# A change to a kernel

A Trainium2 kernel in raw Bass. Each change is traced through the code before it is run; then its result is given, and at the end why.

## The inputs

From the reference program:

~~~python
kernel_name = 'mk_adaln_attn_ffn_d2_seqx_r4_9964f8'
~~~

The reference program's inputs, by name, type and shape:

~~~text
x: float32 [2, 1024, 256]
cond_64: float32 [2, 64]
fside_16xSxS_0: float32 [16, 1024, 1024]
mask_BxS_bk0: bool [2, 1024]
mask_BxS_bf1: bool [2, 1024]
L0_cond_wt: float32 [8, 256]
L0_cond_wg: float32 [8, 64]
L0_cond_w_gate: float32 [8, 256, 128]
L0_cond_w_up: float32 [8, 256, 128]
L0_cond_w_down: float32 [8, 128, 256]
L0_cond_sw_gate: float32 [256, 256]
L0_cond_sw_up: float32 [256, 256]
L0_cond_sw_down: float32 [256, 256]
L0_attn_Wq: float32 [256, 256]
L0_attn_Wkv: float32 [256, 512]
L0_attn_Wo: float32 [256, 256]
L0_cond2_g_in: float32 [256]
L0_cond2_null_attn_bias: float32 [16]
L0_cond2_Wq: float32 [256, 1024]
L0_cond2_Wkv: float32 [256, 128]
L0_cond2_Wo: float32 [1024, 256]
L0_cond2_g_out: float32 [256]
L0_ffn_w1: float32 [1024, 256]
L0_ffn_conv_w: float32 [1024, 1, 3]
L0_ffn_conv_b: float32 [1024]
L0_ffn_w2: float32 [256, 1024]
L1_cond_g_norm: float32 [256]
L1_cond_Wq: float32 [256, 1024]
L1_cond_Wkv: float32 [256, 128]
L1_cond_q_scale: float32 [64]
L1_cond_k_scale: float32 [64]
L1_cond_null_attn_bias: float32 [16]
L1_cond_w0: float32 [1, 256]
L1_cond_b0: float32 [256]
L1_cond_g0: float32 [256]
L1_cond_w1: float32 [256, 256]
L1_cond_b1: float32 [256]
L1_cond_g1: float32 [256]
L1_cond_w2: float32 [256, 16]
L1_cond_b2: float32 [16]
L1_cond_Wout: float32 [1024, 256]
L1_cond_g_out: float32 [256]
L1_attn_Wq: float32 [256, 128]
L1_attn_Wk: float32 [256, 128]
L1_attn_Wv: float32 [256, 128]
L1_attn_Wo: float32 [128, 256]
L1_cond2_g_in: float32 [256]
L1_cond2_null_attn_bias: float32 [16]
L1_cond2_Wq: float32 [256, 1024]
L1_cond2_Wkv: float32 [256, 128]
L1_cond2_Wo: float32 [1024, 256]
L1_cond2_g_out: float32 [256]
L1_ffn_Wr: float32 [256, 8]
L1_ffn_W1: float32 [8, 256, 1024]
L1_ffn_b1: float32 [8, 1024]
L1_ffn_W2: float32 [8, 1024, 256]
L1_ffn_b2: float32 [8, 256]
~~~

## The kernel

This version passes the check below. Parts that the changes do not touch are left out, as marked.

~~~python
from contextlib import ExitStack, contextmanager
import numpy as np
import concourse.bass as bass
from concourse import mybir
F32 = mybir.dt.float32
BF16 = mybir.dt.bfloat16
U32 = mybir.dt.uint32
I32 = mybir.dt.int32
U8 = mybir.dt.uint8
F32R = mybir.dt.float32r
ALU = mybir.AluOpType
ACT = mybir.ActivationFunctionType
AX = mybir.AxisListType
P = 128
# ... lines 15 to 43 left out
def turn_tensor(nc, pe, m, src, turned, freed, ready=None, tiles_ready=1, n_tiles=NT):
    for g in range(n_tiles // 4):
        if ready is not None:
            pe.wait_ge(ready, tiles_ready * (g + 1))
        for c in range(DC):
# ... lines 49 to 51 left out
            for t in range(4):
                last = nc.tensor.transpose(m.T[c][:, t * P:(t + 1) * P],
                                           src[:, 4 * g + t, c * P:(c + 1) * P], m.ident[:, :])
# ... lines 55 to 115 left out
def stage_setup(nc, m, d):
    loaded, made = m.sem("setup_loaded"), m.sem("setup_made")
    with nc.Block() as block:
# ... lines 119 to 123 left out
        def _(pool):
            nc.gpsimd.memset(m.ident[:, :], 0.0).then_inc(made, 1)
            nc.gpsimd.memset(m.ones[:, :], 1.0).then_inc(made, 1)
            pool.wait_ge(made, 2)
            nc.gpsimd.affine_select(out=m.ident[:, :], in_=m.ident[:, :], compare_op=ALU.not_equal, fill=1.0,
                                    base=0, pattern=[[-1, P]], channel_multiplier=1).then_inc(made, 1)
            pool.wait_ge(made, 3)
            nc.gpsimd.tensor_copy(m.identb[:, :], m.ident[:, :]).then_inc(made, 1)
def route_vector(nc, dve, m, k, logits, scale, tiny, E, sem, exped):
# ... lines 133 to 137 left out
    wide = [P, NT, E]
    step(nc.vector.tensor_scalar(k.l[:, :, :], logits, scale, None, ALU.mult))
    step(nc.vector.tensor_reduce(k.mx[:, :], k.l[:, :, :], AX.X, ALU.max))
    step(nc.vector.tensor_tensor(k.l[:, :, :], k.l[:, :, :], k.mx[:, :].unsqueeze(2).broadcast_to(wide),
# ... lines 142 to 145 left out
    step(nc.vector.tensor_tensor(k.l[:, :, :], k.l[:, :, :], k.mx[:, :].unsqueeze(2).broadcast_to(wide),
                                 ALU.mult))
    for t in range(NT):
        last = nc.vector.max(k.top[:, t, :], k.l[:, t, :])
    step(last)
    for t in range(NT):
        last = nc.vector.max_index(k.idx[:, t, :], k.top[:, t, :], k.l[:, t, :])
# ... lines 153 to 157 left out
    step(nc.vector.tensor_tensor(k.w2[:, :, :], k.top[:, :, 0:2],
                                 k.mx[:, :].unsqueeze(2).broadcast_to([P, NT, 2]), ALU.mult))
    number = k.iota[:, 0:E].unsqueeze(1).broadcast_to(wide)
    for c, hot in enumerate((k.l, k.hot)):
        step(nc.vector.tensor_tensor(hot[:, :, :], number, k.idxf[:, :, c:c + 1].broadcast_to(wide), ALU.is_equal))
        step(nc.vector.tensor_tensor(hot[:, :, :], hot[:, :, :], k.w2[:, :, c:c + 1].broadcast_to(wide), ALU.mult))
# ... lines 164 to 182 left out
def stage_moe0(nc, m, d):
    E, EA = 8, 10
# ... lines 185 to 209 left out
    with nc.Block() as block:
# ... lines 211 to 239 left out
        def _(dve):
            dve.wait_ge(small, 48)
            nc.vector.tensor_copy(gb[:, :, :], g[:, :].unsqueeze(2).broadcast_to([64, B, P])).then_inc(g_wide, 1)
# ... lines 243 to 320 left out
def plan(units, heads, per_head, ahead, first, last):
    R, U = heads * per_head, len(units)
    end = U if last or not ahead else U + 2
# ... lines 324 to 335 left out
    for n, blocks in enumerate(blocks_of):
# ... lines 337 to 344 left out
        for kb in range(blocks):
# ... lines 346 to 355 left out
            if kb == 0:
                steps.append(("den", n))
# ... lines 358 to 373 left out
def stage_attention(nc, m, d, a):
    H, PH, U = a.heads, a.per_head, len(a.units)
# ... lines 376 to 387 left out
    qk, added, exped, turned, by_a, by_d, null_arg, null_exp, den, inv, wide, spread, spread_sb, done, pick, pick_pool = (
        m.sem(f"{n_}_{s}") for s in ("qk", "added", "exped", "turned", "copied_act", "copied_dve", "null_arg",
                                     "null_exp", "den", "inv", "inv_wide", "spread", "spread_sb", "done", "pick", "pick_pool"))
# ... lines 391 to 401 left out
    RB = [m.sb(f"{n_}_rb{i}", [P, PH, P], F32, at + i * 1024) for i in range(2)]
    RS = m.sb(f"{n_}_rs", [P, PH * P], F32, at + 2048)
    at += 2048 + 1024
    tiny = [m.sb(f"{n_}_{s}{i}", [P, R], F32, at + 64 * q + 32 * i)
            for q, s in enumerate(("negm", "rsum", "nulla", "nulle", "dn", "rinv")) for i in range(2)]
    negm, rsum, nulla, nulle, dn, rinv = (tiny[2 * q:2 * q + 2] for q in range(6))
# ... lines 408 to 450 left out
    with nc.Block() as block:
# ... lines 452 to 456 left out
        def _(pool):
            def run(it, steps):
# ... lines 459 to 462 left out
                for step in steps:
# ... lines 464 to 468 left out
                    if step[0] == "den":
                        n = step[1]
                        pool.wait_ge(inv, it * U + n + 1)
                        if before(it, n):
                            pool.wait_ge(spread, it * U + n - 1)
                        if a.iters > 1:
                            hold(nc.gpsimd, pick_pool)
                        nc.gpsimd.tensor_copy(RB[n % 2][:, :, :].rearrange("p s (h w) -> p s h w", h=H),
                                              rinv[n % 2][:, :].rearrange("p (h s) -> p s h", s=PH).unsqueeze(3)
                                              .broadcast_to([P, PH, H, W])).then_inc(wide, 1)
# ... lines 479 to 484 left out
        def _(pe):
            def attend(it, n, kb, c):
# ... lines 487 to 495 left out
                if kb == q0 + PH - 1:
                    pe.wait_ge(wide, it * U + n + 1)
                    for s in range(PH):
                        last = nc.tensor.transpose(m.O[n % 2][:, 256 + s * P:256 + (s + 1) * P], RB[n % 2][:, s, :],
                                                   m.ident[:, :])
                    last.then_inc(spread, 1)
            def run(it, steps):
                if not a.ahead:
                    a.tensor_first(pe, it)
                for step in steps:
# ... lines 506 to 521 left out
                    elif step[0] == "chunk":
# ... lines 523 to 527 left out
                        for r in range(R):
                            if blk(n, r)[2] >= kb:
                                last = nc.tensor.transpose(m.T[c % 2][:, r * P:(r + 1) * P],
                                                           Pr[n % 2][r][:, kb * P:(kb + 1) * P], m.ident[:, :])
# ... lines 532 to 538 left out
        def _(act):
            def run(it, steps):
                if not a.ahead:
                    a.scalar_first(act, it)
                for step in steps:
# ... lines 544 to 563 left out
                    elif step[0] == "fin":
                        n = step[1]
                        act.wait_ge(spread, it * U + n + 1)
# ... lines 567 to 571 left out
        def _(dve):
            def run(it, steps):
                if not a.ahead:
                    a.vector_first(dve, it)
                for step in steps:
# ... lines 577 to 602 left out
                    elif step[0] == "den":
# ... lines 604 to 606 left out
                        if a.null:
                            dve.wait_ge(null_exp, it * U + n + 1)
                            nc.vector.tensor_tensor(dn[n % 2][:, :], rsum[n % 2][:, :], nulle[n % 2][:, :],
                                                    ALU.add).then_inc(den, 1)
                            dve.wait_ge(den, it * U + n + 1)
                            total = dn[n % 2]
                        if before(it, n):
                            dve.wait_ge(wide, it * U + n - 1)
                        nc.vector.reciprocal(rinv[n % 2][:, :], total[:, :]).then_inc(inv, 1)
# ... lines 616 to 622 left out
def stage_project_norm(nc, m, name, proj, src, dst, xt, g_row, g_ready, at, also=None, more=None):
# ... lines 624 to 629 left out
    with nc.Block() as block:
# ... lines 631 to 635 left out
        def _(pe):
            def turn(g):
                pe.wait_ge(finished, 4 * per_tile * (g + 1))
                for c in range(DC):
# ... lines 640 to 642 left out
                    for t in range(4):
                        last = nc.tensor.transpose(m.T[c][:, t * P:(t + 1) * P], dst[:, 4 * g + t, c * P:(c + 1) * P], m.ident[:, :])
# ... lines 645 to 731 left out
def attn0_order(units):
# ... lines 733 to 747 left out
    for u in range(units):
        queue = maxima(u + 1) if u + 1 < units else []
        given = taken = 0
        for G in range(2):
            for kb in range(4 * G + 4):
# ... lines 753 to 760 left out
                for step in due:
                    steps.append(step)
                    if step[0] == "den":
                        late.append(("spread", step[1]))
                if waiting is not None:
                    steps.append(("attend",) + waiting)
                    if waiting[2] == 4 * waiting[1] + 3:
                        steps.append(("save", 2 * waiting[0] + waiting[1]))
                        late.append(("den", 2 * waiting[0] + waiting[1]))
                waiting = (u, G, kb)
        steps += queue
    last = 2 * units - 1
    return steps + [("attend",) + waiting] + late + [("save", last), ("den", last), ("spread", last)]
def stage_attn0(nc, m, d):
    H, G4, HD, W, VS = 16, 4, 16, 32, 20
# ... lines 776 to 791 left out
    RB = [m.sb(f"attn0_rb{i}", [P, 4, P], F32, at + i * 2048) for i in range(2)]
# ... lines 793 to 801 left out
    rinv = [m.sb(f"attn0_rinv{i}", [P, 16], F32, at + 128 + i * 64) for i in range(2)]
# ... lines 803 to 813 left out
    slots = [s for s in steps if s[0] in ("max", "turn", "den", "spread")]
# ... lines 815 to 822 left out
    with nc.Block() as block:
# ... lines 824 to 872 left out
        def _(pool):
# ... lines 874 to 889 left out
            for step in steps:
                if step[0] == "den":
                    gi = step[1]
                    pool.wait_ge(inverted, gi + 1)
                    if gi >= 2:
                        pool.wait_ge(made, slot_of[("spread", gi - 2)] + 1)
                    nc.gpsimd.tensor_copy(RB[gi % 2][:, :, :].rearrange("p b (h w) -> p b h w", w=W),
                                          rinv[gi % 2][:, :].rearrange("p (b h) -> p b h", h=G4).unsqueeze(3)
                                          .broadcast_to([P, 4, G4, W])).then_inc(widened, 1)
        @block.tensor
        def _(pe):
# ... lines 901 to 932 left out
            for step in steps:
# ... lines 934 to 947 left out
                elif step[0] == "turn":
# ... lines 949 to 951 left out
                    nc.tensor.transpose(out[0:16, 0:P], mx[G][:, :], m.ident[:, :]).then_inc(made, 1)
# ... lines 953 to 976 left out
                elif step[0] == "den":
# ... lines 978 to 980 left out
                    for qb in range(4):
                        last = nc.tensor.matmul(out[:, qb * G4:(qb + 1) * G4], OS[gi % 2][:, qb * P:(qb + 1) * P],
                                                m.ident[:, HD::W], start=True, stop=True)
                    last.then_inc(made, 1)
                elif step[0] == "spread":
# ... lines 986 to 988 left out
                    for qb in range(4):
                        last = nc.tensor.transpose(out[:, qb * P:(qb + 1) * P], RB[gi % 2][:, qb, :], m.ident[:, :])
# ... lines 991 to 1010 left out
        def _(dve):
            nc.vector.tensor_copy(r(unit[:, :]), m.ident[:, :]).then_inc(constants, 1)
# ... lines 1013 to 1038 left out
            for step in steps:
                if step[0] not in ("max", "turn", "den", "spread"):
# ... lines 1041 to 1064 left out
                elif step[0] == "den":
# ... lines 1066 to 1068 left out
                    nc.vector.reciprocal(rinv[gi % 2][:, :], src[:, 0:16]).then_inc(inverted, 1)
                    dve.wait_ge(inverted, gi + 1)
                    hold(nc.vector, used)
                elif step[0] == "spread":
                    gi = step[1]
                    u, G = divmod(gi, 2)
                    tokens = u % B * S + G * GRP
                    nc.vector.tensor_tensor(OT[:, u // B, tokens:tokens + GRP], OS[gi % 2][:, :], src[:, 0:GRP],
                                            ALU.mult).then_inc(normed, 1)
                    dve.wait_ge(normed, gi + 1)
                    hold(nc.vector, used)
HEADS, HD = 16, 64
PAIRS = HEADS // 2
SIDE_AT = [sum((q + 1) * P for q in range(qb)) for qb in range(QB + 1)]
MQA_UNITS = [(pair, b, q0) for pair in range(PAIRS) for b in range(B) for q0 in range(0, QB, 2)]
PAIR_UNITS = B * QB // 2
Q_CUTS = 8
Q_SLOTS = 4
PT_SLOTS = 6
ROW_RING = 70
ROWS_AHEAD = 44
SMALL = 4
def mqa_ring():
    places, need, live, at = {}, {}, [], 0
    for u, (_, _, q0) in enumerate(MQA_UNITS):
        for r in range(4):
            n = q0 + r % 2 + 1
            if at + n > ROW_RING:
                at = 0
            over = [x for x in live if x[0] < at + n and at < x[0] + x[1]]
            need[u, r] = max([x[2] for x in over], default=-1)
            live = [x for x in live if x not in over] + [(at, n, u)]
            places[u, r] = at
            at += n
    return places, need
def mqa_order():
    places, need = mqa_ring()
    rows = [(u, r) for u in range(len(MQA_UNITS)) for r in range(4)]
    steps, spreads, waiting = [], [], []
    ahead, finished, chunk, n_groups = 0, -1, 0, 0
    def place(limit, most):
        nonlocal ahead
        exps = []
        while rows and len(exps) < most and need[rows[0]] <= finished:
            blocks = MQA_UNITS[rows[0][0]][2] + rows[0][1] % 2 + 1
            if ahead + blocks > limit:
                break
            ahead += blocks
            steps.append(("row",) + rows[0])
            exps.append(("exp",) + rows.pop(0))
        steps.extend(exps)
    def attend(c):
        steps.append(("attend",) + c)
        if c[1] == MQA_UNITS[c[0]][2] + 1:
            if spreads and spreads[0][1] == c[0]:
                steps.append(("spread", spreads.pop(0)[1]))
            steps.append(("out", c[0]))
    place(ROWS_AHEAD, len(rows))
    for u, (_, _, q0) in enumerate(MQA_UNITS):
        for g in range(0, q0 + 2, 2):
            if g == 0:
                steps.append(("null", u))
            for kb in (g, g + 1):
                steps.append(("turn", u, kb, chunk))
                waiting.append((u, kb, chunk))
                chunk += 1
                ahead -= 4 if kb <= q0 else 2
            if g == 0:
                steps.append(("den", u))
                spreads.append((n_groups, u))
            if g == q0:
                finished = u
            place(ROWS_AHEAD, 2)
            if spreads and n_groups - spreads[0][0] >= 2:
                steps.append(("spread", spreads.pop(0)[1]))
            while len(waiting) > 4:
                attend(waiting.pop(0))
            place(ROWS_AHEAD, len(rows))
            n_groups += 1
    for c in waiting:
        attend(c)
    return steps
def stage_mqa_queries(nc, m, d, name, q):
    Q1, K1, KW, K2, V, W0, SA, null_t, nk = q.Q1, q.K1, q.KW, q.K2, q.V, q.W0, q.SA, q.null_t, q.nk
    cut, wkv, wq_all, wn, nv, nv_row, nv_wide, NB, mask = q.cut, q.wkv, q.wq_all, q.wn, q.nv, q.nv_row, q.nv_wide, q.NB, q.mask
    stored, loaded, load_queries = q.stored, q.loaded, q.load_queries
    keyed, k_taken, valued, v_taken, cut_k = (m.sem(f"{name}_{s}") for s in ("keyed", "k_taken", "valued", "v_taken", "k_cut"))
    nulled, null_made, null_taken, null_turned, k_cleared = (m.sem(f"{name}_{s}") for s in (
        "nulled", "null_made", "null_taken", "null_turned", "k_cleared"))
    q_made, q_high, q_low = (m.sem(f"{name}_{s}") for s in ("q_made", "q_high", "q_low"))
    NULLED = 1
    NULL_READY = NULLED + 2
    JOBS = PAIRS * NG
    null_bank = m.T[1][:, 0:NT * HEADS].rearrange("p (t h) -> p t h", t=NT)
    with nc.Block() as block:
        @block.sync
        def _(sp):
            first = {7: 0, 11: 2}
            for j in range(JOBS):
                pair, g = divmod(j, NG)
                sp.wait_ge(q_low, j + 1)
                sp.dma_start(d["mqa_q"][:, pair * P:(pair + 1) * P, g * GRP:(g + 1) * GRP].rearrange("a p n -> p a n"),
                             cut[j % Q_CUTS][:, :, :]).then_inc(stored[j % Q_CUTS], 16)
                if j in first:
                    load_queries(sp, first[j])
                    load_queries(sp, first[j] + 1)
        @block.gpsimd
        def _(pool):
            nc.gpsimd.memset(K1[HD:P, :], 0.0).then_inc(k_cleared, 1)
        @block.tensor
        def _(pe):
            def project(j):
                pair, g = divmod(j, NG)
                if j < 4:
                    pe.wait_ge(k_taken, j + 1)
                else:
                    pe.wait_ge(q_low, j - 3)
                for c in range(DC):
                    last = nc.tensor.matmul(m.SH[j % 4], wq_all[:, c, pair * P:(pair + 1) * P], m.XT[:, c, g * GRP:(g + 1) * GRP],
                                            start=(c == 0), stop=(c == DC - 1))
                last.then_inc(q_made, 1)
            pe.wait_ge(loaded, q.n_loads)
            for g in range(NG):
                for c in range(DC):
                    last = nc.tensor.matmul(m.SH[g][0:HD, :], wkv[:, c, 0:HD], m.XT[:, c, g * GRP:(g + 1) * GRP],
                                            start=(c == 0), stop=(c == DC - 1))
                last.then_inc(keyed, 1)
            for t in range(NT):
                if t >= 2:
                    pe.wait_ge(v_taken, t - 1)
                for c in range(DC):
                    last = nc.tensor.matmul(m.O[t % 2][:, 0:HD], m.XT[:, c, t * P:(t + 1) * P], wkv[:, c, HD:2 * HD],
                                            start=(c == 0), stop=(c == DC - 1))
                last.then_inc(valued, 1)
            pe.wait_ge(v_taken, NT)
            def null_scores(g):
                if g == 0:
                    pe.wait_ge(nulled, NULL_READY)
                else:
                    pe.wait_ge(null_taken, g)
                for c in range(DC):
                    last = nc.tensor.matmul(m.T[0][0:HEADS, :], W0[:, c, :], m.XT[:, c, g * GRP:(g + 1) * GRP],
                                            start=(c == 0), stop=(c == DC - 1))
# ... lines 1212 to 1217 left out
            for t in range(NT):
                last = nc.tensor.matmul(null_bank[:, t, :], null_t[:, t * P:(t + 1) * P], m.ident[0:HEADS, 0:HEADS],
# ... lines 1220 to 1235 left out
        def _(dve):
# ... lines 1237 to 1239 left out
            for i in range(Q_SLOTS):
                nc.vector.tensor_copy(r32(Q1[i][HD:P, :, :]).rearrange("p h (s q) -> p (h s) q", q=P),
                                      m.ones[HD:P, :].unsqueeze(1).broadcast_to([HD, 4, P]))
# ... lines 1243 to 1248 left out
            nc.vector.tensor_tensor(wn[:, :, :], wq_all[:, :, :].rearrange("p c (h w) -> p (c h) w", w=HD),
                                    nk[:, :].unsqueeze(1).broadcast_to([P, DC * HEADS, HD]), ALU.mult).then_inc(nulled, 1)
# ... lines 1251 to 1275 left out
def stage_mqa_cosine(nc, m, d, name, q):
    K1, KW, K2, V, W0, SA, null_t, nk, cut = q.K1, q.KW, q.K2, q.V, q.W0, q.SA, q.null_t, q.nk, q.cut
    wide = HEADS * HD
    r = m.R
    sq = [m.sb(f"{name}_q_sq{i}", [P, wide], F32, r + i * 4096) for i in range(2)]
    unit = [m.sb(f"{name}_q_unit{i}", [P, wide], F32, r + 8192 + i * 4096) for i in range(2)]
# ... lines 1282 to 1301 left out
    with nc.Block() as block:
# ... lines 1303 to 1314 left out
        def _(pool):
# ... lines 1316 to 1318 left out
            nc.gpsimd.tensor_tensor(q.wn[:, :, :], q.wq_all[:, :, :].rearrange("p c (h w) -> p (c h) w", w=HD),
                                    nk[:, :].unsqueeze(1).broadcast_to([P, DC * HEADS, HD]), ALU.mult).then_inc(gained, 1)
        @block.tensor
        def _(pe):
# ... lines 1323 to 1330 left out
            def turn_queries(t):
# ... lines 1332 to 1335 left out
                for pair in range(PAIRS):
                    last = nc.tensor.transpose(m.T2[:, pair * P:(pair + 1) * P], unit[t % 2][:, pair * P:(pair + 1) * P], m.ident[:, :])
                last.then_inc(turned, 1)
            def turn_keys(g):
# ... lines 1340 to 1344 left out
                for t in range(4):
                    last = nc.tensor.transpose(m.O[g % 2][0:HD, t * P:(t + 1) * P], k_rows[:, 4 * g + t, :], m.ident[:, :])
# ... lines 1347 to 1373 left out
            for t in range(NT):
                last = nc.tensor.matmul(null_bank[:, t, :], null_t[:, t * P:(t + 1) * P], m.ident[0:HEADS, 0:HEADS],
# ... lines 1376 to 1421 left out
        def _(dve):
# ... lines 1423 to 1445 left out
            nc.vector.tensor_tensor(k_rows[:, :, :], k_rows[:, :, :], k_inv[:, :].unsqueeze(2).broadcast_to([P, NT, HD]),
# ... lines 1447 to 1450 left out
            def unite(t):
# ... lines 1452 to 1458 left out
                nc.vector.tensor_tensor(heads(unit[t % 2][:, :]), heads(m.S[t % 2][:, :]),
                                        q_inv[:, t, :].unsqueeze(2).broadcast_to(per_head), ALU.mult).then_inc(united, 1)
# ... lines 1461 to 1464 left out
            for t in range(NT):
# ... lines 1466 to 1475 left out
                if t == 1:
                    for i in range(Q_SLOTS):
                        nc.vector.tensor_copy(r32(q.Q1[i][HD:P, :, :]).rearrange("p h (s q) -> p (h s) q", q=P),
                                              m.ones[HD:P, :].unsqueeze(1).broadcast_to([HD, 4, P]))
# ... lines 1480 to 1488 left out
            nc.vector.scalar_tensor_tensor(SA[:, :, :], SA[:, :, :], -1.0, nb_row[:, :].unsqueeze(1).broadcast_to([P, NT, HEADS]),
# ... lines 1490 to 1597 left out
    q.SA = SA
    q.null_t = null_t
    q.nk = nk
    q.cut = cut
    q.wkv = wkv
    q.wq_all = wq_all
    q.wn = wn
    q.nv = nv
    q.nv_row = nv_row
    q.nv_wide = nv_wide
    q.NB = NB
    q.mask = mask
    q.stored = stored
    q.loaded = loaded
    q.load_queries = load_queries
    q.ks_row = ks_row
    q.qs_row = qs_row
    q.nk2 = nk2
    q.tiny = tiny
    q.qs = qs
    q.ks = ks
    q.n_loads, q.null_bias = n_loads[0], w.null_bias
    if cosine:
        stage_mqa_cosine(nc, m, d, name, q)
    else:
        stage_mqa_queries(nc, m, d, name, q)
    a = Parts()
    a.n_cuts = n_cuts
    a.Q1 = Q1
    a.Q2 = Q2
    a.K1 = K1
    a.K2 = K2
    a.V = V
    a.SA = SA
    a.side = side
    a.toep = toep
    a.loop_at = loop_at
    a.q_in = q_in
    a.stored = stored
    a.side_loaded = side_loaded
    a.toep_loaded = toep_loaded
    a.load_queries = load_queries
    a.load_side = load_side
    a.load_toep = load_toep
    a.w_out = m.sb(name + "_wo", [P, PAIRS, D], F32, loop_at + 12288)
    a.load_out = lambda sp: sp.dma_start(a.w_out[:, :, :], w.wo.rearrange("(c p) d -> p c d", p=P)).then_inc(wo_loaded, 16)
    stage_mqa_loop(nc, m, d, name, cosine, a)
    proj, row = Parts(), Parts()
    row.nv_wide = nv_wide
    row.out = m.sb(name + "_null_row", [P, D], F32, loop_at + 20480)
    proj.n_chunks, proj.w, proj.heads, proj.row, proj.loaded = PAIRS, a.w_out, m.OT, row, (wo_loaded, 16)
    stage_project_norm(nc, m, name + "_post", proj, m.Y, m.Y, m.XT, g_out, (loaded, 16), loop_at + 21504,
                       also=w.prefetch, more=w.more)
def stage_mqa_loop(nc, m, d, name, cosine, a):
    U = len(MQA_UNITS)
    steps = mqa_order()
    turns = [m.T[0], m.T[1], m.O[1]]
    sums = [m.O[0]]
    TN, ON = len(turns), len(sums)
    slots = [s for s in steps if s[0] in ("turn", "spread")]
    slot_of = {s: i for i, s in enumerate(slots)}
    row_of = {s[1:]: i for i, s in enumerate(s for s in steps if s[0] == "row")}
    chunks = sum(q0 + 2 for _, _, q0 in MQA_UNITS)
    last_chunk = [sum(q0 + 2 for _, _, q0 in MQA_UNITS[:u + 1]) for u in range(U)]
    at = a.loop_at
    places, _ = mqa_ring()
    ring = m.sb(name + "_p", [P, ROW_RING * P], F32, at)
    at += ROW_RING * P * 4
    PT = [m.sb(f"{name}_pt{i}", [P, 4 * P], F32, m.XTAT + i * 2048) for i in range(PT_SLOTS)]
    RS = [m.sb(f"{name}_rs{i}", [P, 2 * P], F32, m.XTAT + 2048 * PT_SLOTS + i * 1024) for i in range(2)]
    RB = [m.sb(f"{name}_rb{i}", [P, 2, P], F32, m.XTAT + 2048 * PT_SLOTS + 2048 + i * 1024) for i in range(2)]
    small = [m.sb(f"{name}_{s}", [P, SMALL, 4], F32, at + 16 * SMALL * q)
             for q, s in enumerate(("negm", "rsum", "nulla", "nulle", "dn", "rinv"))]
    negm, rsum, nulla, nulle, dn, rinv = ([t[:, i, :] for i in range(SMALL)] for t in small)
    qk, added, exped, turned, by_act, by_dve, attended, null_arg, null_exp, den, inv, wide, spread, spread_sb, done = (
        m.sem(f"{name}_{s}") for s in ("qk", "added", "exped", "turned", "copied_act", "copied_dve", "attended", "null_arg",
                                       "null_exp", "den", "inv", "inv_wide", "spread", "spread_sb", "done"))
    side_masked = [m.sem(f"{name}_side_masked{g}") for g in range(4)]
    def block_of(u, r):
        pair, b, q0 = MQA_UNITS[u]
        return r // 2, b, q0 + r % 2
    def probs(u, r, lo, hi):
        return ring[:, (places[u, r] + lo) * P:(places[u, r] + hi) * P]
    def live(u, kb):
        return max(0, kb - MQA_UNITS[u][2])
    def on_act(c):
        return c % 2 == 0
    def copied(engine, c):
        engine.wait_ge(by_act if on_act(c) else by_dve, c // 2 + 1)
    def slot_free(pe, step):
        k = slot_of[step] - TN
        if k >= 0 and slots[k][0] == "turn":
            copied(pe, slots[k][3])
        elif k >= 0:
            pe.wait_ge(spread_sb, slots[k][1] + 1)
        return turns[slot_of[step] % TN]
    def slot_bank(step):
        return turns[slot_of[step] % TN]
    def copy_views(step):
        _, u, kb, c = step
        cut = lambda x: x.rearrange("p (h s q) -> p h s q", s=2, q=P)[:, :, live(u, kb):2, :]
        return cut(PT[c % PT_SLOTS][:, :]), cut(slot_bank(step)[:, :])
    def toep_back(u, h, L):
        cols = a.toep[MQA_UNITS[u][0] % 2][h][:, 0:L]
        return bass.AP(cols.tensor, cols.offset + L - 1, [cols.ap[0], [-1, L]])
    with nc.Block() as block:
        @block.sync
        def _(sp):
            if cosine:
                for i in range(a.n_cuts):
                    sp.wait_ge(a.stored[i], 32 * (NT // a.n_cuts))
                a.load_toep(sp, 0)
                a.load_toep(sp, 1)
            for u, (pair, b, q0) in enumerate(MQA_UNITS):
                n = u % PAIR_UNITS
                sp.wait_ge(added, 4 * (u + 1))
                if u + Q_SLOTS < U:
                    a.load_queries(sp, u + Q_SLOTS)
                if not cosine and n >= 4 and pair + 1 < PAIRS:
                    a.load_side(sp, pair + 1, n - 4)
                if cosine and n == PAIR_UNITS - 1 and pair + 2 < PAIRS:
                    a.load_toep(sp, pair + 2)
            sp.wait_ge(turned, last_chunk[U - 2])
            a.load_out(sp)
        @block.gpsimd
        def _(pool):
            def mask_side(pair, g):
                pool.wait_ge(a.side_loaded[g], (pair + 1) * 64)
                for h in range(2):
                    for q in (2 * g, 2 * g + 1):
                        block_ = a.side[h][:, SIDE_AT[q + 1] - P:SIDE_AT[q + 1]]
                        last = nc.gpsimd.affine_select(out=block_, in_=block_, compare_op=ALU.is_ge, fill=FAR, base=0,
                                                       pattern=[[-1, P]], channel_multiplier=1)
                last.then_inc(side_masked[g], 1)
            if not cosine:
                for g in range(4):
                    mask_side(0, g)
            for step in steps:
                if step[0] == "row" and step[2] == 0 and not cosine:
                    pair, n = divmod(step[1], PAIR_UNITS)
                    if n < 2 and pair > 0:
                        mask_side(pair, n + 2)
                    if n >= 6 and pair + 1 < PAIRS:
                        mask_side(pair + 1, n - 6)
                if step[0] == "den":
                    u = step[1]
                    pool.wait_ge(inv, u + 1)
                    if u >= 2:
                        pool.wait_ge(spread, u - 1)
                    nc.gpsimd.tensor_copy(RB[u % 2][:, :, :].rearrange("p s (h w) -> p s h w", h=2),
                                          rinv[u % SMALL][:, :].rearrange("p (h s) -> p s h", s=2).unsqueeze(3)
                                          .broadcast_to([P, 2, 2, HD])).then_inc(wide, 1)
        @block.tensor
        def _(pe):
            c32 = lambda x: x.bitcast(F32R)
            for step in steps:
                if step[0] == "row":
                    _, u, r = step
                    h, b, q = block_of(u, r)
                    k, i, s = row_of[(u, r)], u % Q_SLOTS, r % 2
                    if r == 0:
                        pe.wait_ge(a.q_in[i], 48 * (u // Q_SLOTS + 1))
                    if k >= 2:
                        pe.wait_ge(added, k - 1)
                    L = (q + 1) * P
                    for lo in range(0, L, 512):
                        hi = min(lo + 512, L)
                        keys = slice(b * S + lo, b * S + hi)
                        nc.tensor.matmul(m.S[k % 2][:, lo:hi], c32(a.Q1[i][:, h, s * P:(s + 1) * P]), c32(a.K1[:, keys]),
                                         start=True, stop=False)
                        last = nc.tensor.matmul(m.S[k % 2][:, lo:hi], c32(a.Q2[i][:, h, s * P:(s + 1) * P]), c32(a.K2[:, keys]),
                                                start=False, stop=True)
                    last.then_inc(qk, 1)
                elif step[0] == "turn":
                    _, u, kb, c = step
                    if kb == 0:
                        pe.wait_ge(exped, 4 * (u + 1))
                    out = slot_free(pe, step)
                    for r in range(4):
                        if block_of(u, r)[2] >= kb:
                            last = nc.tensor.transpose(out[:, r * P:(r + 1) * P], probs(u, r, kb, kb + 1), m.ident[:, :])
                    last.then_inc(turned, 1)
                elif step[0] == "attend":
                    _, u, kb, c = step
                    pair, b, q0 = MQA_UNITS[u]
                    copied(pe, c)
                    if kb == 0 and u >= ON:
                        pe.wait_ge(done, u - ON + 1)
                    s0 = live(u, kb)
                    for h in range(2):
                        last = nc.tensor.matmul(sums[u % ON][h * HD:(h + 1) * HD, s0 * P:2 * P], a.V[:, b * QB + kb, :],
                                                PT[c % PT_SLOTS][:, (2 * h + s0) * P:(h + 1) * 2 * P],
                                                start=(kb == 0), stop=(kb == q0 + 1))
                    last.then_inc(attended, 1)
                elif step[0] == "spread":
                    u = step[1]
                    out = slot_free(pe, step)
                    pe.wait_ge(wide, u + 1)
                    for s in range(2):
                        last = nc.tensor.transpose(out[:, s * P:(s + 1) * P], RB[u % 2][:, s, :], m.ident[:, :])
                    last.then_inc(spread, 1)
        @block.scalar
        def _(act):
            for step in steps:
                if step[0] == "exp":
                    _, u, r = step
                    p = probs(u, r, 0, block_of(u, r)[2] + 1)
                    act.wait_ge(added, row_of[(u, r)] + 1)
                    nc.scalar.activation(p, p, ACT.Exp, bias=negm[u % SMALL][:, r:r + 1], scale=-1.0,
                                         accum_out=rsum[u % SMALL][:, r:r + 1]).then_inc(exped, 1)
                elif step[0] == "turn" and on_act(step[3]):
                    act.wait_ge(turned, step[3] + 1)
                    o, i = copy_views(step)
                    nc.scalar.copy(o, i).then_inc(by_act, 1)
                elif step[0] == "null":
                    u = step[1]
                    act.wait_ge(null_arg, u + 1)
                    nc.scalar.activation(nulle[u % SMALL][:, :], nulla[u % SMALL][:, :], ACT.Exp).then_inc(null_exp, 1)
                elif step[0] == "spread":
                    u = step[1]
                    act.wait_ge(spread, u + 1)
                    if u >= 2:
                        act.wait_ge(done, u - 1)
                    nc.scalar.copy(RS[u % 2][:, :], slot_bank(step)[:, 0:2 * P]).then_inc(spread_sb, 1)
        @block.vector
        def _(dve):
            for step in steps:
                if step[0] == "row":
                    _, u, r = step
                    h, b, q = block_of(u, r)
                    pair, n = divmod(u, PAIR_UNITS)
                    k, L = row_of[(u, r)], (q + 1) * P
                    if cosine and n == 0 and r == 0:
                        dve.wait_ge(a.toep_loaded[pair % 2], 32 * (pair // 2 + 1))
                    if not cosine and n < 4 and r == 0:
                        dve.wait_ge(side_masked[n], pair + 1)
                    dve.wait_ge(qk, k + 1)
                    head, t = 2 * pair + h, b * QB + q
                    nc.vector.tensor_tensor_reduce(
                        out=probs(u, r, 0, q + 1), in0=m.S[k % 2][:, 0:L],
                        in1=toep_back(u, h, L) if cosine else a.side[h][:, SIDE_AT[q]:SIDE_AT[q + 1]],
                        scale=-1.0, scalar=a.SA[:, t, head:head + 1], op0=ALU.add, op1=ALU.min,
                        accum_out=negm[u % SMALL][:, r:r + 1]).then_inc(added, 1)
                elif step[0] == "turn" and not on_act(step[3]):
                    dve.wait_ge(turned, step[3] + 1)
                    o, i = copy_views(step)
                    nc.vector.tensor_copy(o, i).then_inc(by_dve, 1)
                elif step[0] == "null":
                    u = step[1]
                    pair, b, q0 = MQA_UNITS[u]
                    t = b * QB + q0
                    dve.wait_ge(added, 4 * (u + 1))
                    nc.vector.tensor_tensor(nulla[u % SMALL][:, :].rearrange("p (h s) -> p h s", s=2),
                                            negm[u % SMALL][:, :].rearrange("p (h s) -> p h s", s=2),
                                            a.SA[:, t:t + 2, 2 * pair:2 * pair + 2].rearrange("p s h -> p h s"),
                                            ALU.subtract).then_inc(null_arg, 1)
                elif step[0] == "den":
                    u = step[1]
                    dve.wait_ge(exped, 4 * (u + 1))
                    dve.wait_ge(null_exp, u + 1)
                    nc.vector.tensor_tensor(dn[u % SMALL][:, :], rsum[u % SMALL][:, :], nulle[u % SMALL][:, :], ALU.add).then_inc(den, 1)
                    dve.wait_ge(den, u + 1)
                    if u >= SMALL:
                        dve.wait_ge(wide, u - SMALL + 1)
                    nc.vector.reciprocal(rinv[u % SMALL][:, :], dn[u % SMALL][:, :]).then_inc(inv, 1)
                elif step[0] == "out":
                    u = step[1]
                    pair, b, q0 = MQA_UNITS[u]
                    if u == 0 and not cosine:
                        for i in range(Q_CUTS):
                            dve.wait_ge(a.stored[i], 16 * (PAIRS * NG // Q_CUTS))
                    dve.wait_ge(attended, last_chunk[u])
                    dve.wait_ge(spread_sb, u + 1)
                    tokens = b * S + q0 * P
                    nc.vector.tensor_tensor(m.OT[:, pair, tokens:tokens + 2 * P], sums[u % ON][:, 0:2 * P], RS[u % 2][:, :],
                                            ALU.mult).then_inc(done, 1)
def stage_cond2_0(nc, m, d):
    w = Parts()
    w.wq = d["L0_cond2_Wq"]
    w.wkv = d["L0_cond2_Wkv"]
    w.wo = d["L0_cond2_Wo"]
    w.g_in = d["L0_cond2_g_in"]
    w.g_out = d["L0_cond2_g_out"]
    w.null_bias = d["L0_cond2_null_attn_bias"]
    w.mask = d["mask_bk0"]
    w.front = Parts()
    w.front.n_chunks, w.front.w, w.front.heads, w.front.row, w.front.loaded = 4, m.attn0_wo, m.attn0_out, None, (m.attn0_wo_loaded, 16)
    f = ffn0_parts(nc, m, d)
    w.prefetch, w.more = f.loads, f
    stage_mqa(nc, m, d, "cond2_0", w, False)
    stage_ffn0(nc, m, d, f)
def stage_cond2_1(nc, m, d):
    w = Parts()
    w.wq = d["L1_cond2_Wq"]
    w.wkv = d["L1_cond2_Wkv"]
    w.wo = d["L1_cond2_Wo"]
    w.g_in = d["L1_cond2_g_in"]
    w.g_out = d["L1_cond2_g_out"]
    w.null_bias = d["L1_cond2_null_attn_bias"]
    w.mask = d["mask_bk0"]
    w.front = Parts()
    w.front.n_chunks, w.front.w, w.front.heads, w.front.row, w.front.loaded = 1, m.attn1_wo, m.OT, None, (m.attn1_loaded, 64)
    def prefetch(sp, projected):
        sp.dma_start(m.moe1_wr[:, :, :], d["L1_ffn_Wr"].rearrange("(c p) e -> p c e", p=P)).then_inc(m.moe1_wr_loaded, 16)
        expert_loads(sp, nc, m, d, range(4, 8))
        sp.wait_ge(projected, NT)
        expert_loads(sp, nc, m, d, range(4))
    w.prefetch, w.more = prefetch, None
    stage_mqa(nc, m, d, "cond2_1", w, False)
def ffn0_parts(nc, m, d):
    F, LIMIT = 1024, 127.0
    FC = F // P
    p = Parts()
    r = m.R + 65536
    p.w1q = m.sb("ffn0_w1q", [P, DC, F], F32, r)
    p.w2q = m.sb("ffn0_w2q", [P, FC, D], BF16, r + 8192)
    wr = [m.sb(f"ffn0_wr{i}", [P, DC * F], F32, r + 12288 + 8192 * i) for i in range(2)]
    w1 = m.sb("ffn0_w1", [P, DC, F], F32, r + 28672)
    w2 = m.sb("ffn0_w2", [P, FC, D], F32, r + 36864)
    r += 45056
    wsum = m.sb("ffn0_wsum", [P, 8], F32, r)
    p.wmean = m.sb("ffn0_wmean", [P, 8], F32, m.R + 144544)
    wscale = m.sb("ffn0_wscale", [P, 8], F32, r + 32)
    cs = m.sb("ffn0_cs", [P, NT], F32, r + 64)
    cinv = m.sb("ffn0_cinv", [P, NT], F32, r + 128)
    loaded, weighed, summed, meaned, scaled, rounding, quantised, measured, limited, rounded, rowed = (
        m.sem("ffn0_" + s) for s in ("loaded", "weighed", "summed", "meaned", "scaled", "rounding", "weights_rounded", "measured",
                                     "limited", "rounded", "rows_rounded"))
    measured_inv = m.sem("ffn0_inverse_scales")
    p.finished, p.per_tile = rowed, 1
    def loads(sp, ready):
        sp.dma_start(w1[:, :, :], d["ffn0_w1_t"].rearrange("(c p) f -> p c f", p=P)).then_inc(loaded, 16)
        sp.dma_start(w2[:, :, :], d["ffn0_w2_t"].rearrange("(c p) f -> p c f", p=P)).then_inc(loaded, 16)
    def tensor(pe, t):
# ... lines 1932 to 1981 left out
def stage_ffn0(nc, m, d, p):
# ... lines 1983 to 1994 left out
    wide = m.sb("ffn0_wide", [P, NT, P], F32, r)
# ... lines 1996 to 2009 left out
    HQ = [m.sb("ffn0_hq0", [P, FC, S], BF16, m.XTAT), m.sb("ffn0_hq1", [P, FC, S], BF16, m.YAT)]
# ... lines 2011 to 2014 left out
    top_turned, steps2, widened, spread, spread_sb, scaled_up, moved, whole_act, whole_dve, ready = (
        m.sem("ffn0_" + s) for s in ("top_turned", "steps2", "scales_wide", "spread", "spread_sb", "scaled_up", "moved",
# ... lines 2017 to 2023 left out
    with nc.Block() as block:
# ... lines 2025 to 2036 left out
        def _(pe):
# ... lines 2038 to 2048 left out
            for b in range(B):
                pe.wait_ge(topped, JOBS - 2 * B + b + 1)
                for t in range(HB):
                    last = nc.tensor.transpose(m.S[b][:, t * P:(t + 1) * P], top[:, b, t * P:(t + 1) * P], m.ident[:, :])
                last.then_inc(top_turned, 1)
            for b in range(B):
                pe.wait_ge(widened, b + 1)
                for t in range(HB):
                    last = nc.tensor.transpose(m.S[b][:, t * P:(t + 1) * P], wide[:, b * HB + t, :], m.ident[:, :])
                last.then_inc(spread, 1)
# ... lines 2059 to 2071 left out
        def _(dve):
# ... lines 2073 to 2096 left out
            for b in range(B):
# ... lines 2098 to 2103 left out
                nc.vector.tensor_copy(wide[:, h, :], hs[:, h].unsqueeze(2).broadcast_to([P, HB, P])).then_inc(widened, 1)
# ... lines 2105 to 2133 left out
        def _(act):
# ... lines 2135 to 2158 left out
            for b in range(B):
                act.wait_ge(spread, b + 1)
# ... lines 2161 to 2342 left out
def stage_moe1(nc, m, d):
    E, F = EXPERTS, 1024
    FC, K, TS = F // P, 2, EXPERT_TILES
# ... lines 2346 to 2375 left out
    before = m.sb("moe1_before", [P, P], BF16, r)
# ... lines 2377 to 2394 left out
    where_row = m.sb("moe1_where_row", [P, NK, P], BF16, m.XTAT)
    away = m.sb("moe1_tiles_away", [P, NK, TS], F32, m.XTAT + 8192)
    raw = [m.sb(f"moe1_raw{i}", [P, F], F32, m.XTAT + i * 4096) for i in range(2)]
    hid = [m.sb(f"moe1_hid{i}", [P, FC, P], F32, m.XTAT + 8192 + i * 4096) for i in range(2)]
    where_tile = m.sb("moe1_where_tile", [P, NK, 3, TS], BF16, m.YAT)
    logits_t = m.sb("moe1_logits_t", [E, B * S], F32, r - 8192)
    back = m.sb("moe1_back", [P, K, NT, D], F32, m.R)
# ... lines 2402 to 2413 left out
    wide = [P, NT, E]
    with nc.Block() as block:
# ... lines 2416 to 2436 left out
        def _(pool):
# ... lines 2438 to 2474 left out
            for g in range(4):
                t = 4 * g + 3
                pool.wait_ge(back_in[g], 16 * K)
                nc.gpsimd.tensor_tensor(back[:, :, t, :], back[:, :, t, :], k.w2[:, t, :].unsqueeze(2).broadcast_to([P, K, D]),
# ... lines 2479 to 2483 left out
        def _(pe):
# ... lines 2485 to 2490 left out
            for t in range(NT):
                pe.wait_ge(lined_sb, t // 4 + 1)
                last = nc.tensor.matmul(m.O[0][:, t * E:(t + 1) * E], logits_t[:, t * P:(t + 1) * P], m.ident[0:E, 0:E],
# ... lines 2494 to 2509 left out
            def turn_rows(s):
# ... lines 2511 to 2513 left out
                for c in range(DC):
                    last = nc.tensor.transpose(m.O[1][:, c * P:(c + 1) * P], xg[s % GATHERS][:, c * P:(c + 1) * P], m.ident[:, :])
# ... lines 2516 to 2526 left out
            def turn_hidden(s):
                for half in range(2):
# ... lines 2529 to 2531 left out
                    for f in range(4):
                        at = half * GRP + f * P
                        last = nc.tensor.transpose(m.T[half][:, f * P:(f + 1) * P], raw[s % 2][:, at:at + P], m.ident[:, :])
# ... lines 2535 to 2589 left out
        def _(dve):
# ... lines 2591 to 2603 left out
            step(nc.vector.tensor_tensor(k.l[:, :, :], k.l[:, :, :], k.mx[:, :].unsqueeze(2).broadcast_to(wide), ALU.subtract))
# ... lines 2605 to 2607 left out
            step(nc.vector.tensor_tensor(k.l[:, :, :], k.l[:, :, :], k.mx[:, :].unsqueeze(2).broadcast_to(wide), ALU.mult))
# ... lines 2609 to 2615 left out
            count = number[:, 0:E].unsqueeze(1).broadcast_to(wide)
            for c in range(K):
                last = nc.vector.tensor_tensor(k.hot[:, c, :, :], count, k.idxf[:, :, c:c + 1].broadcast_to(wide), ALU.is_equal)
# ... lines 2619 to 2623 left out
            step(nc.vector.tensor_tensor(k.w2[:, :, :], k.top[:, :, 0:K], k.mx[:, :].unsqueeze(2).broadcast_to([P, NT, K]), ALU.mult))
# ... lines 2625 to 2629 left out
            step(nc.vector.tensor_tensor(summed[:, :, :], upto[:, :, :], tiles[:, :].unsqueeze(1).broadcast_to([P, E, E]), ALU.mult))
            step(nc.vector.tensor_reduce(ends[:, :], summed[:, :, :], AX.X, ALU.add))
            step(nc.vector.tensor_tensor(starts[:, :], ends[:, :], tiles[:, :], ALU.subtract))
            step(nc.vector.scalar_tensor_tensor(base[:, :, :], starts[:, :].unsqueeze(1).broadcast_to(wide), float(P), rank,
# ... lines 2634 to 2643 left out
            step(nc.vector.tensor_tensor(away[:, :, :], number[:, 0:TS].unsqueeze(1).broadcast_to(spot),
                                         major[:, :].unsqueeze(2).broadcast_to(spot), ALU.subtract))
            dve.wait_ge(x_stored, 16)
            nc.vector.scalar_tensor_tensor(where_tile[:, :, 0, :], away[:, :, :], 0.0, choice[:, :].unsqueeze(2).broadcast_to(spot),
# ... lines 2648 to 2650 left out
            for c in range(K):
                nc.vector.tensor_tensor(where_row[:, c * NT:(c + 1) * NT, :], number_b[:, :].unsqueeze(1).broadcast_to([P, NT, P]),
                                        minor_b[:, c * NT:(c + 1) * NT].unsqueeze(2).broadcast_to([P, NT, P]),
                                        ALU.is_equal).then_inc(spotted, 1)
            step(nc.vector.tensor_tensor(past[:, :, :], ends[:, :].unsqueeze(1).broadcast_to([P, TS, E]),
                                         number[:, 0:TS].unsqueeze(2).broadcast_to([P, TS, E]), ALU.is_le))
# ... lines 2657 to 2695 left out
def memory(nc, ctx):
    m = Parts()
    m.sb = lambda name, shape, dt, at: nc.alloc_sbuf_tensor_at(name, shape, dt, offset=at)
# ... lines 2699 to 2701 left out
    m.ident = m.sb("ident", [P, P], F32, base + 16384)
    m.identb = m.sb("identb", [P, P], BF16, base + 16896)
    m.ones = m.sb("ones", [P, P], F32, base + 17152)
    m.XTAT = base + 17664
    m.XT = m.sb("feat", [P, DC, B * S], F32, m.XTAT)
# ... lines 2707 to 2711 left out
    m.attn0_out = m.sb("attn0_out", [P, 4, B * S], F32, m.XTAT)
# ... lines 2713 to 2787 left out
~~~

## The check

Each version is built for the chip and then run in the instruction-level simulator with its race detector on. The run must end, and the outputs must be finite and agree with the reference within bounds. A version can fail by a data race, a semaphore race, a deadlock, NaN or inf, wrong values, a read of memory that it has not written, or a refusal by the build. The simulator fills memory that was never written with NaN and refuses most reads of bytes that still belong to an earlier tile.

## Change 1, to the kernel above

~~~diff
--- before.py
+++ after.py
@@ -1665,7 +1665,6 @@
     at += ROW_RING * P * 4
     PT = [m.sb(f"{name}_pt{i}", [P, 4 * P], F32, m.XTAT + i * 2048) for i in range(PT_SLOTS)]
     RS = [m.sb(f"{name}_rs{i}", [P, 2 * P], F32, m.XTAT + 2048 * PT_SLOTS + i * 1024) for i in range(2)]
-    RB = [m.sb(f"{name}_rb{i}", [P, 2, P], F32, m.XTAT + 2048 * PT_SLOTS + 2048 + i * 1024) for i in range(2)]
     small = [m.sb(f"{name}_{s}", [P, SMALL, 4], F32, at + 16 * SMALL * q)
              for q, s in enumerate(("negm", "rsum", "nulla", "nulle", "dn", "rinv"))]
     negm, rsum, nulla, nulle, dn, rinv = ([t[:, i, :] for i in range(SMALL)] for t in small)
@@ -1739,14 +1738,6 @@
                         mask_side(pair, n + 2)
                     if n >= 6 and pair + 1 < PAIRS:
                         mask_side(pair + 1, n - 6)
-                if step[0] == "den":
-                    u = step[1]
-                    pool.wait_ge(inv, u + 1)
-                    if u >= 2:
-                        pool.wait_ge(spread, u - 1)
-                    nc.gpsimd.tensor_copy(RB[u % 2][:, :, :].rearrange("p s (h w) -> p s h w", h=2),
-                                          rinv[u % SMALL][:, :].rearrange("p (h s) -> p s h", s=2).unsqueeze(3)
-                                          .broadcast_to([P, 2, 2, HD])).then_inc(wide, 1)
         @block.tensor
         def _(pe):
             c32 = lambda x: x.bitcast(F32R)
@@ -1792,9 +1783,10 @@
                 elif step[0] == "spread":
                     u = step[1]
                     out = slot_free(pe, step)
-                    pe.wait_ge(wide, u + 1)
+                    pe.wait_ge(inv, u + 1)
                     for s in range(2):
-                        last = nc.tensor.transpose(out[:, s * P:(s + 1) * P], RB[u % 2][:, s, :], m.ident[:, :])
+                        wide = rinv[u % SMALL][:, s::2].unsqueeze(2).broadcast_to([P, 2, HD])
+                        last = nc.tensor.transpose(out[:, s * P:(s + 1) * P], wide, m.ident[:, :])
                     last.then_inc(spread, 1)
         @block.scalar
         def _(act):
@@ -1858,7 +1850,7 @@
                     nc.vector.tensor_tensor(dn[u % SMALL][:, :], rsum[u % SMALL][:, :], nulle[u % SMALL][:, :], ALU.add).then_inc(den, 1)
                     dve.wait_ge(den, u + 1)
                     if u >= SMALL:
-                        dve.wait_ge(wide, u - SMALL + 1)
+                        dve.wait_ge(spread, u - SMALL + 1)
                     nc.vector.reciprocal(rinv[u % SMALL][:, :], dn[u % SMALL][:, :]).then_inc(inv, 1)
                 elif step[0] == "out":
                     u = step[1]
~~~

### Trace

1. The diff, in order.
 - Hunk 1 drops both `RB` buffers, each [128, 2, 128] F32 (1024 bytes per partition), at `m.XTAT + 2048 * PT_SLOTS + 2048`.
 - Hunk 2 drops the Pool "den" branch: a wait on `inv`, a wait on `spread`, the widening copy from `rinv` into `RB`, and the increment of `wide`.
 - Hunk 3 makes the PE "spread" branch wait on `inv` at u + 1. It binds a local `wide` to a [P, 2, HD] view of `rinv` with step 0 on its last dim, and transposes that view.
 - Hunk 4 makes the DVE guard before `reciprocal` wait on `spread` at u - SMALL + 1 instead of `wide`.

2. Names. Does assigning `wide` inside the PE function break an earlier use of it there? Assignment makes it local to `def _(pe)`. The only former use there was `pe.wait_ge(wide, u + 1)`, which now names `inv`. The view is assigned before `transpose` uses it. The Pool use is removed and the DVE use now says `spread`. No printed line of this stage waits on semaphore `wide`, so a semaphore that is never incremented holds nothing. `RB` has no remaining reader in the stage. Closed.

3. Values. `RB` held `rinv[...].rearrange("p (h s) -> p s h", s=2)` widened over w = 64, so RB[p, s, 64h + w] = rinv[p, 2h + s]. The new view `rinv[u % SMALL][:, s::2]` takes columns 0 and 2 for s = 0, and columns 1 and 3 for s = 1. These are 2h + s for h = 0, 1. With `unsqueeze(2)` and the broadcast to 64, the flattened column is 64h + w. The transpose therefore puts rinv[p, 2h + s] at output partition 64h + w, column s*128 + p. That agrees with `sums`, which places head h at partitions h*HD to (h+1)*HD and query block s in columns s*P onward. The same 128 by 128 numbers reach PSUM.

4. Write before read. Who writes `rinv[u % SMALL]` before PE reads it? DVE's `nc.vector.reciprocal(rinv[u % SMALL][:, :], dn[u % SMALL][:, :]).then_inc(inv, 1)` writes all four columns. PE waits on `inv` at u + 1. For u = 0 that is 1, for u = 30 it is 31, and for u = 63 (8 pairs of 8 units) it is 64. Increments come only from DVE, one per unit in unit order, each attached to the producing instruction. The read is ordered, with no dependence on the lost Pool hop.

5. Overwrite of a slot still being read. `rinv` has four slots. The reciprocal for u = 4 rewrites slot 0, after `dve.wait_ge(spread, 1)`. `spread` is incremented by the last of the two transposes of unit 0. Does the increment on the second transpose cover the first? The Trainium skill's TensorE page says MATMULs start and complete in program order, and a PE transpose is a MATMUL. It also says LDWEIGHTS may be pulled ahead of in-flight MATMULs, which moves a read earlier. Could such a read pass the `inv` wait? That wait precedes both transposes on PE's stream, so their operands are not issued before it passes. For u = 63 the guard is `spread` >= 60, covering unit 59, the previous owner of slot 3. Spreads are popped from the front, so their count follows unit order.

6. Deadlock. DVE's "den" u now waits on PE's "spread" u - 4. Is that spread earlier in `steps`? In `mqa_order`, `spreads.append((n_groups, u))` comes with "den". A pop follows when `n_groups - spreads[0][0] >= 2`, one per group, or sooner in `attend`. Units 0 to 3 have q0 = 0, 2, 4, 6, giving 1, 2, 3, 4 groups. Unit 0's den is at group 0 and its spread comes no later than group 2. Unit 1's den is at group 1 and its spread comes by group 3. Unit 4's den is at group 10, long after spread 0. Every unit has at least one group, so four units later means at least four groups, while pops need two and keep pace with one push per unit. Each guard points backward.

7. PE's spread itself waits through `slot_free` on a copy or `spread_sb` of a slot three earlier in the list, and on `inv` from an earlier "den". ACT's spread waits on `done` at u - 1, produced by "out" u - 2. That out is earlier: its spread is popped before it and its chunks lag by only four. The new cross-engine edge agrees with list order, so no cycle forms.

8. Waits removed with the Pool block. `pool.wait_ge(inv, u + 1)` and `pool.wait_ge(spread, u - 1)` also paced the later `mask_side` calls. Can masking now run too early? `mask_side` waits for `a.side_loaded[g]` at (pair + 1) * 64. The load for a next pair is issued by SP after `sp.wait_ge(added, 4 * (u + 1))` with n >= 4, for group n - 4. Unit n = 4 + g is the last reader of group g's blocks in that pair. DVE still waits on `side_masked[n]` before the next pair reads. Loads, masking and reads remain chained without the den pacing. With `cosine` true, Pool's loop issues nothing; the printed callers of `stage_mqa` pass False.

9. PSUM. Output banks `turns`, the waits of `slot_free` and the ACT copy `RS` <- `slot_bank(step)[:, 0:2 * P]` are unchanged. Both transposes write [128, 128] F32 ranges in one bank, as before. No collision is added.

10. Operand legality. The transposed input is now [[row, 128], [2, 2], [0, 64]] in SBUF. Partitions come from dim 0, as the skill's SBUF page requires; that page also says an operand is a start address with step/num pairs in a 4-D layout, so two free dims are encodable. The start is a multiple of 4 bytes. The stationary count is 2 * 64 = 128 columns. FWL does not apply to FP32, so its column-step condition is not in play. Does the builder accept a rank-3 input against a rank-2 output in `transpose`? Other PE calls printed have effectively rank-2 operands, apart from a strided `m.ident[:, HD::W]`. The skill does not say whether `transpose` compares ranks, and no printed line decides it. This point stays open as a risk, not a finding.

11. Weighing. Values, ordering, slot reuse and progress all hold. The riskiest new access is PE's broadcast read of `rinv`; its data is guarded by `pe.wait_ge(inv, u + 1)` and its reuse by `dve.wait_ge(spread, u - SMALL + 1)`. The remaining doubt is a builder refusal of the rank-3, step-0 transpose input. The forecast is a pass, with refusal as the main alternative.

Verdict before the run: it passes the check (chance of passing: 68 in 100).

### Result

The version was refused by the build.

~~~text
AssertionError: matmul: the stationary operand (lhsT) lowers to [[16, 128], [2, 2], [0, 64]], which must be a [K, M] pattern with exactly one free dimension (got 3 dims including the partition dim); slice or rearrange lhsT so its free dims merge (the compiler back end: "RHS AP can only have one free dimension")
  line 1879, in stage_cond2_0: stage_mqa(nc, m, d, "cond2_0", w, False)
  line 1644, in stage_mqa: stage_mqa_loop(nc, m, d, name, cosine, a)
  line 1741, in stage_mqa_loop: @block.tensor
  line 1789, in _: last = nc.tensor.transpose(out[:, s * P:(s + 1) * P], wide, m.ident[:, :])
~~~

## Trying a fix

The message refuses the stationary operand of the "spread" transpose at line 1789. `rinv` comes from a [P, SMALL, 4] tensor, so its partition step is 4 * 4 = 16. The change's `s::2` adds [2, 2] and the broadcast adds [0, 64]. A step-2 pair over a step-0 run cannot merge, but the stationary operand takes one free dimension. Step 10 accepted two free dims and doubted only the rank comparison. A repair must feed each head separately: column 2h + s of `rinv`, broadcast to 64, gives a single [0, 64] free dim. Its transpose fills output partitions h * HD to (h + 1) * HD. Returning to a widened buffer would undo the change. No other printed transpose or matmul has a strided-and-broadcast stationary operand.

~~~diff
--- before.py
+++ after.py
@@ -1786,6 +1786,8 @@
                     pe.wait_ge(inv, u + 1)
                     for s in range(2):
-                        wide = rinv[u % SMALL][:, s::2].unsqueeze(2).broadcast_to([P, 2, HD])
-                        last = nc.tensor.transpose(out[:, s * P:(s + 1) * P], wide, m.ident[:, :])
+                        for h in range(2):
+                            last = nc.tensor.transpose(out[h * HD:(h + 1) * HD, s * P:(s + 1) * P],
+                                                       rinv[u % SMALL][:, 2 * h + s:2 * h + s + 1].broadcast_to([P, HD]),
+                                                       m.ident[:, :])
                     last.then_inc(spread, 1)
         @block.scalar
~~~

Each stationary operand becomes [[16, 128], [0, 64]], one free dimension with 64 columns. Four transposes cover all 128 output partitions and both column blocks, with the increment on the last. The printed "attend" matmuls already write halves at partitions 0 and 64, and `turn_keys` transposes [128, 64] inputs. The remaining risks are a check on the step-0 stationary operand or on a transpose output starting at partition 64. The waits on `inv` and `spread` still order the reads and slot reuse. Chance of passing: 82 in 100.

The patched version was refused by the build.

~~~text
DOES NOT COMPILE: (Matmult: I-7732)Source Kernel "kernel:"File "kernel.py",line 1789 [INTERNAL_ERROR] [NCC_IBIR151] PSUM partition on transpose matrix multiplication outputs must be 0, got partition 64 instead!
[cut]
~~~

### A second try, on top of the first

The first fault is gone: the one-free-dim message no longer appears. The patch fell short, because its split placed half of the transposes where a transpose may not write. The new message at line 1789 says that a transpose output in PSUM must start at partition 0 and got 64. For h = 1 the patched slice starts at h * HD = 64; for h = 0 it starts at 0. The message is cut only after this rule is stated. An ordinary matmul is the form that "attend" already uses for `sums` at h * HD. With `m.ident` moving and the broadcast column stationary, lhsT.T @ identity gives the same numbers. Each product is complete by itself, so it needs `start=True, stop=True`, as the printed attn0 "den" products against `m.ident` have.

~~~diff
--- before.py
+++ after.py
@@ -1787,7 +1787,7 @@
                     for s in range(2):
                         for h in range(2):
-                            last = nc.tensor.transpose(out[h * HD:(h + 1) * HD, s * P:(s + 1) * P],
-                                                       rinv[u % SMALL][:, 2 * h + s:2 * h + s + 1].broadcast_to([P, HD]),
-                                                       m.ident[:, :])
+                            last = nc.tensor.matmul(out[h * HD:(h + 1) * HD, s * P:(s + 1) * P],
+                                                    rinv[u % SMALL][:, 2 * h + s:2 * h + s + 1].broadcast_to([P, HD]),
+                                                    m.ident[:, :], start=True, stop=True)
                     last.then_inc(spread, 1)
         @block.scalar
~~~

The partition-0 rule in the message names transposes, and "attend" already places matmul outputs at partition 64. Each of the four products is closed, so clearing written-bits in its own quadrants loses no pending sum. The sums contain one nonzero term times 1.0, so rounding should stay within bounds. The remaining risk is a refusal of the step-0 stationary pattern or a fault hidden until the simulator runs; the waits traced before support a pass. Chance of passing: 87 in 100.

The patched version passed the check.

The pass confirms that the build takes a step-0 stationary operand with one free dim and that the matmul's outputs at partition 64 stay within the check's bounds; it was not run on a chip. The patch cures the fault and keeps the change: no `RB`, no Pool copy. It gives up the plain transpose: four products against `m.ident` replace two transposes, and bit-exact equality is not shown. No other printed place needs mending.

## Why change 1 failed

The rule that decides the case comes from the build's message: the stationary operand must be a [K, M] pattern with exactly one free dimension. The message also shows that the data argument of `transpose` is taken as that operand. Before the change `RB[u % 2][:, s, :]`, a contiguous run of 128 elements made by the Pool copy, kept to it.

The first try met a second rule, which its own split brought in: the output in PSUM of a float32 transpose, as here, starts at partition 0. The float32 matmuls here are free of that rule, as "attend" and the last run show.

On a chip. The build refuses this version, so no program exists and nothing reaches a chip.

The trace in hindsight. Step 10 reached the right operand and left it open. It reasoned that "two free dims are encodable" from the general 4-D operand layout on the SBUF page. That layout says what an operand can encode, not what the matmul's weight operand accepts.

The step also asked the wrong question, whether `transpose` compares the rank of input and output. The merge arithmetic was never done: two free dims merge only if the outer step equals the inner step times the inner count, and 2 is not 0 * 64.

The printed code offered a hint: every other transpose input shown, such as `src[:, 4 * g + t, c * P:(c + 1) * P]`, has one free dim, and the kernel spent a Pool copy plus a semaphore to build `RB`. The strided `m.ident[:, HD::W]` cited there also has a single free dim, and it is the moving operand.

Step 11 named refusal as the main alternative, yet forecast a pass. Steps 3 to 9 did find the values, the order and the slot reuse sound. The patched version keeps the same `inv` and `spread` waits and passed.

To carry over. When a change feeds a broadcast or strided view straight to a TensorE transpose or as a matmul's stationary operand, lower it to [step, count] pairs and check that its free dims merge into one; a general 4-D operand layout does not settle that. If the operand is split, check too that each float32 transpose's output starts at PSUM partition 0, or use a plain float32 matmul against the identity, as here.
